# A change to a kernel

A Trainium2 kernel in raw Bass. Each change is traced through the code before it is run; then its result is given, and at the end why.

## The inputs

The reference program's inputs, by name, type and shape:

~~~text
L0_attn_x: float32 [4, 512, 128]
L0_attn_Wq: float32 [128, 128]
L0_attn_Wk: float32 [8, 128]
L0_attn_Wv: float32 [8, 128]
L0_attn_Wf: float32 [128, 128]
L0_attn_bf: float32 [128]
L0_ffn_gate_kernel: float32 [128, 16]
L0_ffn_gate_bias: float32 [16]
L0_ffn_w_gate: float32 [16, 128, 64]
L0_ffn_w_up: float32 [16, 128, 64]
L0_ffn_w_down: float32 [16, 64, 128]
L0_ffn_sw_gate: float32 [128, 128]
L0_ffn_sw_up: float32 [128, 128]
L0_ffn_sw_down: float32 [128, 128]
~~~

## The kernel

This version passes the check below. Parts that the changes do not touch are left out, as marked.

~~~python
from contextlib import ExitStack
import concourse.bass as bass
from concourse import mybir
ALU = mybir.AluOpType
ACT = mybir.ActivationFunctionType
AX = mybir.AxisListType
F32 = mybir.dt.float32
F32R = mybir.dt.float32r
P = 128
NB, SEQ, D = 4, 512, 128
NT = SEQ // P
E, M = 16, 64
CH = E * M // P + 1
NP2 = CH - 1
GROUPS, TOP_GROUPS, TOP_K, ROUTE_SCALE = 4, 2, 4, 2.5
# ... lines 16 to 22 stand in the diff
G4 = 4
NG = NB * G4
B32, B64 = SEQ // 32, SEQ // 64
W32, W64 = 96, 128
# ... lines 27 to 32 stand in the diff
PASS = NB * CH
SLOTS = PASS + DOWN_LAG
FFN1, ATTN, FFN2 = 0, 1, 2
# ... lines 36 to 62 stand in the diff
XA_STATS = {(FFN1, 19): 0, (FFN1, 30): 1, (ATTN, 1): 2, (ATTN, 5): 3}
XA_NORM = {(FFN1, 20): 0, (FFN1, 31): 1, (ATTN, 2): 2, (ATTN, 6): 3}
XA_COLUMNS = {(FFN1, 22): 0, (ATTN, 0): 1, (ATTN, 4): 2, (ATTN, 8): 3}
Q_PROJ = {(FFN1, 24): 0, (ATTN, 1): 1, (ATTN, 5): 2, (ATTN, 9): 3}
KV_PROJ = {(FFN1, 25): 0, (ATTN, 1): 1, (ATTN, 5): 2, (ATTN, 9): 3}
# ... lines 68 to 74 stand in the diff
def chunks(kind, s, lag):
    if kind == ATTN:
        return []
    first = PASS if kind == FFN2 else 0
    def slot(n):
        return n - first + lag + (FIRST_DELAY[n] if lag and n < len(FIRST_DELAY) else 0)
# ... lines 81 to 87 stand in the diff
        def sb(name, shape, dt=F32):
            return ctx.enter_context(nc.sbuf_tensor(name, shape, dt))
        def ps(name, shape):
            return ctx.enter_context(nc.psum_tensor(name, shape, F32))
        def sem(name):
            return ctx.enter_context(nc.semaphore(name))
        X = sb("X", [P, NB, NT, D])
        wg_hi, wg_lo = sb("wg_hi", [P, CH * P], F32R), sb("wg_lo", [P, CH * P], F32R)
        wu_hi, wu_lo = sb("wu_hi", [P, CH * P], F32R), sb("wu_lo", [P, CH * P], F32R)
        wd_sb = sb("wd_sb", [P, CH * D])
        gk_raw = sb("gk_raw", [P, E])
        gk_parts = sb("gk_parts", [P, 2, E], F32R)
# ... lines 100 to 108 stand in the diff
        zeros = sb("zeros", [2 * PARTS, 2 * PAD])
        stats, mv = sb("stats", [P, NT, 6]), sb("mv", [P, NT, 2])
        var_eps, rstd = sb("var_eps", [P, NT]), sb("rstd", [P, NT])
        minus_mean, shift = sb("minus_mean", [P, NT]), sb("shift", [P, NT])
        xn = sb("xn", [P, NT, D])
        xt_hi, xt_lo = sb("xt_hi", [P, 2, SEQ], F32R), sb("xt_lo", [P, 2, SEQ], F32R)
        r_exp, r_logit_lo, r_logit = sb("r_exp", [P, NT, E]), sb("r_logit_lo", [P, NT, E]), sb("r_logit", [P, NT, E])
        r_den, r_score, r_choice = sb("r_den", [P, NT, E]), sb("r_score", [P, NT, E]), sb("r_choice", [P, NT, E])
# ... lines 117 to 126 left out
        comb = sb("comb", [P, NT, 32])
        comb_t = sb("comb_t", [E, SEQ])
# ... lines 129 to 138 left out
        v_one = sb("v_one", [P, 2, B64, 32])
# ... lines 140 to 146 left out
        max_t = sb("max_t", [P, 2, 32])
        probs = sb("probs", [P, 2, 4, SEQ])
# ... lines 149 to 155 stand in the diff
        pG, pU = ps("pG", [P, 2, SEQ]), ps("pU", [P, 2, SEQ])
        pY = ps("pY", [P, 2, SEQ])
        p0, p1 = ps("p0", [P, SEQ]), ps("p1", [P, SEQ])
        comb_dram = nc.dram_tensor("comb_dram", (2, E, SEQ), F32, kind="Internal").ap()
        q_dram = nc.dram_tensor("q_dram", (2, NH, PARTS, SEQ), F32, kind="Internal").ap()
# ... lines 161 to 165 left out
        x_in = [sem(f"x_in{b}") for b in range(NB)]
        wg_in, wu_in, wd_in = ([sem(f"{w}_in{i}") for i in range(3)] for w in ("wg", "wu", "wd"))
        ident_in_done, gk_in, route_in, attn_w_in, out_done = (
            sem(n) for n in ("ident_in_done", "gk_in", "route_in", "attn_w_in", "out_done"))
        rows_moved, rows_in, pads_in = sem("rows_moved"), sem("rows_in"), sem("pads_in")
        zeroed, diag_zeroed, pads_zeroed, v_zeroed = (
            sem(n) for n in ("zeroed", "diag_zeroed", "pads_zeroed", "v_zeroed"))
# ... lines 173 to 179 stand in the diff
        logits_psum, logits_lo_done, logits_done = sem("logits_psum"), sem("logits_lo_done"), sem("logits_done")
        gate_exp_done, route_step = sem("gate_exp_done"), sem("route_step")
        comb_psum, comb_t_done, comb_stored = sem("comb_psum"), sem("comb_t_done"), sem("comb_stored")
        c_in = [sem(f"c_in{e}") for e in range(CRING)]
        g_psum, u_psum, silu_done, gu_done = sem("g_psum"), sem("u_psum"), sem("silu_done"), sem("gu_done")
        hid_done, down_done = sem("hid_done"), sem("down_done")
        y_copied, y_back, x_added = sem("y_copied"), sem("y_back"), sem("x_added")
        astats_done, amv_done, aeps_done, arstd_done, acentred_done, axn_done = (
            sem(n) for n in ("astats_done", "amv_done", "aeps_done", "arstd_done", "acentred_done", "axn_done"))
        xa_psum, xa_hi_done, xa_lo_done = sem("xa_psum"), sem("xa_hi_done"), sem("xa_lo_done")
        q_psum, q_hi_done, q_lo_done = sem("q_psum"), sem("q_hi_done"), sem("q_lo_done")
        kv_psum, k_hi_done, k_lo_done, v_cols_done, v_psum, v_done = (
            sem(n) for n in ("kv_psum", "k_hi_done", "k_lo_done", "v_cols_done", "v_psum", "v_done"))
        q_stored, k_stored = sem("q_stored"), sem("k_stored")
        q_stage_in, q_rep_done = sem("q_stage_in"), sem("q_rep_done")
        k_diag_in = [sem(f"k_diag_in{i}") for i in range(2)]
        q_t_in = [sem(f"q_t_in{i}") for i in range(2)]
        m_in = [sem(f"m_in{i}") for i in range(2)]
        k_t_in = [sem(f"k_t_in{i}") for i in range(G4)]
        s_psum, max_done, m_hi_done, m_lo_done, m_t_done = (
            sem(n) for n in ("s_psum", "max_done", "m_hi_done", "m_lo_done", "m_t_done"))
        st_psum, exp_done, pv_psum, o_copied, back_psum = (
            sem(n) for n in ("st_psum", "exp_done", "pv_psum", "o_copied", "back_psum"))
        o_inv_done, o_norm_done, ot_psum, ot_copied, attn_psum, attn_added = (
            sem(n) for n in ("o_inv_done", "o_norm_done", "ot_psum", "ot_copied", "attn_psum", "attn_added"))
        def wait(eng, s, n):
            if n > 0:
                eng.wait_ge(s, n)
# ... lines 208 to 211 left out
        def _(sp):
            x_t = x.rearrange("(u t p) d -> u p t d", p=P, t=NT)
            out_t = out.rearrange("(u t p) d -> u p t d", p=P, t=NT)
            sp.dma_start(X[:, 0], x_t[0]).then_inc(x_in[0], 16)
            sp.dma_start(gk_raw[:], gk).then_inc(gk_in, 16)
            sp.dma_start(ident[:], ident_in).then_inc(ident_in_done, 16)
            for i in range(3):
                sp.dma_start(third(wg_raw, i), third(wg, i)).then_inc(wg_in[i], 16)
                sp.dma_start(third(wu_raw, i), third(wu, i)).then_inc(wu_in[i], 16)
                if i == 0:
                    sp.dma_start(gbias_sb[:], gbias).then_inc(route_in, 16)
                    sp.dma_start(tri[:], tri_in).then_inc(route_in, 16)
                    sp.dma_start(X[:, 1], x_t[1]).then_inc(x_in[1], 16)
            for i in range(3):
                sp.dma_start(third(wd_sb, i), third(wd, i)).then_inc(wd_in[i], 16)
            def combine_weights(r):
                sp.wait_ge(comb_t_done, r + 1)
                sp.dma_start(comb_dram[r % 2], comb_t[:]).then_inc(comb_stored, 16)
                sp.wait_ge(comb_stored, 16 * (r + 1))
                for e in range(NP2):
                    if r > 0:
                        sp.wait_ge(hid_done, hids(CH * (r - 1) + e))
                    sp.dma_start(c_all[:, e], comb_dram[r % 2, 2 * e:2 * e + 2].unsqueeze(0)
                                 .to_broadcast([M, 2, SEQ])).then_inc(c_in[e], 16)
            def store_q(a):
# ... lines 237 to 241 left out
                sp.dma_start(dst[:, 0:HD], q_hi[:].bitcast(F32)).then_inc(q_stored, 16)
                sp.dma_start(dst[:, HD:2 * HD], q_hi[:].bitcast(F32)).then_inc(q_stored, 16)
                sp.wait_ge(q_lo_done, a + 1)
                sp.dma_start(dst[:, 2 * HD:3 * HD], q_lo[:].bitcast(F32)).then_inc(q_stored, 16)
            def store_k(a):
                dst = k_dram[a % 2, :, PAD:PAD + SEQ]
                if a >= 2:
                    sp.wait_ge(k_t_in[G4 - 1], 16 * (a - 1))
                sp.wait_ge(k_hi_done, a + 1)
                sp.dma_start(dst[0:HD], k_hi[:].bitcast(F32)).then_inc(k_stored, 16)
                sp.dma_start(dst[2 * HD:3 * HD], k_hi[:].bitcast(F32)).then_inc(k_stored, 16)
                sp.wait_ge(k_lo_done, a + 1)
                sp.dma_start(dst[HD:2 * HD], k_lo[:].bitcast(F32)).then_inc(k_stored, 16)
            def load_k_diag(a, h):
                sp.wait_ge(k_stored, 48 * (a + 1))
                if a > 0:
                    sp.wait_ge(s_psum, 2 * (G4 * (a - 1) + 2 * h + 2))
# ... lines 259 to 262 left out
            def load_q_stage(a):
                sp.wait_ge(q_stored, 48 * (a + 1))
                wait(sp, q_rep_done, 2 * a)
                rows = q_dram[a % 2].rearrange("(c j) r t -> j r c t", j=4)
                for j in range(4):
                    sp.dma_start(q_stage[PARTS * j:PARTS * (j + 1)].bitcast(F32), rows[j]).then_inc(q_stage_in, 16)
# ... lines 269 to 275 left out
            def load_k_t(a, g):
                sp.wait_ge(k_stored, 48 * (a + 1))
                if a > 0:
                    sp.wait_ge(st_psum, 4 * (G4 * (a - 1) + g + 1))
                sp.dma_start(k_t[0:PARTS, 2 * g:2 * g + 2].bitcast(F32),
                             windows(k_dram[a % 2], P * g, 2, 64, W64)).then_inc(k_t_in[g], 16)
            def store_out(b):
                sp.wait_ge(x_added, NB + b + 1)
                sp.dma_start(out_t[b], X[:, b]).then_inc(out_done, 16)
            combine_weights(0)
            for b in (2, 3):
                sp.dma_start(X[:, b], x_t[b]).then_inc(x_in[b], 16)
            combine_weights(1)
# ... lines 289 to 296 stand in the diff
            sp.dma_start(mask32_dram, mask32_in).then_inc(rows_moved, 16)
            sp.wait_ge(rows_moved, 4 * 16)
            sp.wait_ge(pads_zeroed, 1)
            k_all = k_dram.rearrange("u r t -> (u r) t")
            sp.dma_start(windows(k_all, 0, 2, PAD + SEQ, PAD), zeros[:].rearrange("p (s k) -> p s k", s=2))\
                .then_inc(pads_in, 16)
            for kind, lo, hi in ((0, 0, 1), (1, 1, B64 - 1), (2, B64 - 1, B64)):
                sp.dma_start(k_t[PARTS:KQ, lo:hi].bitcast(F32),
                             krows_dram[:, kind:kind + 1].to_broadcast([KQ - PARTS, hi - lo, W64])).then_inc(rows_in, 16)
            for h in range(2):
                sp.dma_start(q_t[PARTS:KQ - 2, h].bitcast(F32).rearrange("p n (b q) -> p (n b) q", q=64),
                             qrows_dram.unsqueeze(1).to_broadcast([KQ - 2 - PARTS, 2 * NH, 64])).then_inc(rows_in, 16)
            combine_weights(2)
            sp.wait_ge(diag_zeroed, 1)
            sp.dma_start(q_rep[4 * PARTS:P].bitcast(F32).rearrange("p h b c q -> p (h b c) q"),
                         eye32_dram.unsqueeze(1).to_broadcast([32, 4 * B32, 32])).then_inc(rows_in, 16)
            for h in range(2):
                rows = k_diag[4 * PARTS:P, h].bitcast(F32).rearrange("p b j k -> p (b j) k")
# ... lines 315 to 361 left out
            for h in range(2):
                sp.wait_ge(x_added, UNITS + h)
                tiles = slice(h * NT // 2, (h + 1) * NT // 2)
                sp.dma_start(out_t[NB - 1][:, tiles], X[:, NB - 1, tiles]).then_inc(out_done, 16)
            sp.wait_ge(out_done, 16 * (NB + 1))
        @block.gpsimd
        def _(pool):
# ... lines 369 to 372 left out
            pool.memset(comb[:], 0.0).then_inc(zeroed, 1)
            def rstd_of(r):
                pool.wait_ge(mv_done, NT * (r + 1))
                pool.tensor_tensor(var_eps[:], mv[:, :, 1], eps[:], ALU.add).then_inc(eps_done, 1)
                wait(pool, xn_done, NT * r)
# ... lines 378 to 383 left out
            def normalize_attention(a):
                pool.wait_ge(amv_done, NT * (a + 1))
                pool.tensor_tensor(avar_eps[:], amv[:, :, 1], eps[:], ALU.add).then_inc(aeps_done, 1)
                wait(pool, xa_psum, a)
                pool.tensor_tensor(axn[:], X[:, a], amv[:, :, 0:1].to_broadcast([P, NT, D]), ALU.subtract)\
# ... lines 389 to 393 left out
                pool.tensor_tensor(axn[:], axn[:], arstd[:].unsqueeze(2).to_broadcast([P, NT, D]), ALU.mult)\
                    .then_inc(axn_done, 1)
            def hid(n):
                pool.wait_ge(gu_done, n + 1)
# ... lines 398 to 403 stand in the diff
                for part in range(2):
                    pool.dma_start(q_t[KQ - 2 + part:KQ - 1 + part, n % 2].bitcast(F32)
                                   .rearrange("p h t -> p (h t)").rearrange("p (r q) -> p r q", q=32),
                                   max_t[part:P:2, n % 2]).then_inc(m_in[n % 2], 16)
            def spread_q(a, h):
                pool.wait_ge(q_stage_in, 64 * (a + 1))
                if a > 0:
                    pool.wait_ge(s_psum, 2 * (G4 * (a - 1) + 2 * h + 2))
# ... lines 412 to 416 left out
            pool.memset(zeros[:], 0.0).then_inc(pads_zeroed, 1)
            pool.memset(k_diag[:].bitcast(F32), 0.0).then_inc(diag_zeroed, 1)
            pool.memset(v_one[:], 0.0).then_inc(zeroed, 1)
            pool.wait_ge(zeroed, 6)
            pool.memset(v_one[:, :, :, HD:HD + 1], 1.0).then_inc(zeroed, 1)
            for i in (1, 2):
                pool.wait_ge(w_hi_done, 2 * i + 1)
                pool.tensor_tensor(third(wg_lo, i), third(wg_raw, i), third(wg_hi, i).bitcast(F32), ALU.subtract)\
                    .then_inc(w_lo_pool, 1)
            for slot in TIMELINE:
                kind, t = slot
                if slot in X_STATS:
                    rstd_of(X_STATS[slot])
# ... lines 430 to 439 stand in the diff
        def _(act):
            def normalize(r):
                act.wait_ge(shift_done, r + 1)
                wait(act, xt_psum, r)
                for t in range(NT):
                    act.activation(xn[:, t], X[:, r % NB, t], ACT.Identity, bias=shift[:, t:t + 1],
                                   scale=rstd[:, t:t + 1]).then_inc(xn_done, 1)
            def columns_hi(r):
                act.wait_ge(xt_psum, r + 1)
                wait(act, u_psum, CH * (r - 1))
                act.activation(xt_hi[:, r % 2], p0[:], ACT.Copy).then_inc(xt_hi_done, 1)
            def logits_lo(r):
                act.wait_ge(logits_psum, r + 1)
                act.activation(r_logit_lo[:], p0[:, 0:NT * 2 * E].rearrange("p (t h e) -> p t h e", t=NT, h=2)
                               [:, :, 1, :], ACT.Copy).then_inc(logits_lo_done, 1)
            def gate_exp(r):
                act.wait_ge(logits_done, r + 1)
                act.activation(r_exp[:], r_logit[:], ACT.Exp, scale=-1.0).then_inc(gate_exp_done, 1)
# ... lines 458 to 464 stand in the diff
                act.activation(ring[:, n % RING], pG[:, n % 2], ACT.Silu).then_inc(silu_done, 1)
            def copy_y(u):
                act.wait_ge(down_done, CH * (u + 1))
# ... lines 468 to 478 stand in the diff
                act.wait_ge(xa_psum, a + 1)
                wait(act, kv_psum, a)
                act.activation(xa_hi[:], p0[:], ACT.Copy).then_inc(xa_hi_done, 1)
            def q_high(a):
                act.wait_ge(q_psum, a + 1)
                wait(act, q_stored, 48 * a)
                act.activation(q_hi[:], p0[:], ACT.Copy).then_inc(q_hi_done, 1)
            def kv_high(a):
                act.wait_ge(kv_psum, a + 1)
                wait(act, k_stored, 48 * a)
                act.activation(k_hi[:], p0[0:HD, :], ACT.Copy).then_inc(k_hi_done, 1)
                wait(act, v_psum, a)
                act.activation(v_cols[32:64, PAD:PAD + SEQ], p0[32:64, :], ACT.Copy).then_inc(v_cols_done, 1)
            def exps(n, i):
                act.wait_ge(st_psum, 4 * n + i + 1)
                wait(act, pv_psum, n - 1)
                act.activation(probs[:, n % 2, i], pU[:, i % 2], ACT.Exp).then_inc(exp_done, 1)
# ... lines 496 to 506 stand in the diff
            normalize(0)
            def weights_hi(i):
                act.wait_ge(wg_in[i], 16)
                act.activation(third(wg_hi, i), third(wg_raw, i), ACT.Copy).then_inc(w_hi_done, 1)
                act.wait_ge(wu_in[i], 16)
                act.activation(third(wu_hi, i), third(wu_raw, i), ACT.Copy).then_inc(w_hi_done, 1)
# ... lines 513 to 518 left out
            for slot in TIMELINE:
# ... lines 520 to 530 left out
                if slot in X_COLUMNS:
                    columns_hi(X_COLUMNS[slot])
                if slot in LOGITS:
                    logits_lo(LOGITS[slot])
                    gate_exp(LOGITS[slot])
                if kind == ATTN and 0 <= t - 2 < NG:
                    exps(t - 2, 0)
# ... lines 538 to 548 stand in the diff
                    kv_high(KV_PROJ[slot])
                if slot in COMB:
                    combine_columns(COMB[slot])
            for h in range(2):
                cols = slice(h * SEQ // 2, (h + 1) * SEQ // 2)
                act.wait_ge(down_done, CH * UNITS)
                act.wait_ge(y_back, UNITS - 1)
                act.activation(y_sb[:, cols], pY[:, (UNITS - 1) % 2, cols], ACT.Copy).then_inc(y_copied, 1)
        @block.vector
        def _(dve):
            def layernorm(r):
# ... lines 560 to 566 stand in the diff
                wait(dve, shift_done, r)
                for t in range(NT):
                    dve.bn_aggr(mv[:, t], stats[:, t]).then_inc(mv_done, 1)
            def attention_layernorm(a):
                dve.wait_ge(x_added, a + 1)
                for t in range(NT):
                    dve.bn_stats(astats[:, t], X[:, a, t]).then_inc(astats_done, 1)
                dve.wait_ge(astats_done, NT * (a + 1))
                wait(dve, axn_done, a)
                for t in range(NT):
                    dve.bn_aggr(amv[:, t], astats[:, t]).then_inc(amv_done, 1)
# ... lines 578 to 581 left out
            def sum_logits(r):
                dve.wait_ge(logits_lo_done, r + 1)
                dve.tensor_tensor(r_logit[:], p0[:, 0:NT * 2 * E].rearrange("p (t h e) -> p t h e", t=NT, h=2)
                                  [:, :, 0, :], r_logit_lo[:], ALU.add).then_inc(logits_done, 1)
            def route(run, k):
# ... lines 587 to 643 left out
                elif k == 21:
                    wait(dve, comb_psum, run)
# ... lines 646 to 652 left out
            def add_ffn(u):
                dve.wait_ge(y_back, u + 1)
                slab = X[:, u % NB].rearrange("p t d -> p (t d)")
                dve.scalar_tensor_tensor(slab, p1[:], 0.5, slab, ALU.mult, ALU.add).then_inc(x_added, 1)
            def attention_weights_lo():
                dve.wait_ge(attn_hi_done, 1)
# ... lines 659 to 667 stand in the diff
            def q_low(a):
                dve.wait_ge(q_hi_done, a + 1)
                dve.tensor_tensor(q_lo[:], p0[:], q_hi[:].bitcast(F32), ALU.subtract).then_inc(q_lo_done, 1)
            def k_low(a):
                dve.wait_ge(v_cols_done, a + 1)
                dve.tensor_tensor(k_lo[:], p0[0:HD, :], k_hi[:].bitcast(F32), ALU.subtract).then_inc(k_lo_done, 1)
            def v_rows(a):
                dve.wait_ge(v_psum, a + 1)
                wait(dve, pv_psum, G4 * (a - 1))
                dve.tensor_copy(v_one[:, a % 2, :, 0:HD], p0[:, 0:B64 * 32].rearrange("p (i d) -> p i d", d=32)
                                [:, :, 0:HD]).then_inc(v_done, 1)
            def negated_max(n, h):
                dve.wait_ge(s_psum, 2 * n + h + 1)
                wait(dve, m_lo_done, n)
# ... lines 682 to 684 left out
            def max_columns(n):
                dve.wait_ge(max_done, 2 * n + 2)
                wait(dve, m_t_done, n)
                dve.tensor_copy(max_parts[:, :, :, 0].bitcast(F32R), neg_max[:]).then_inc(m_hi_done, 1)
                dve.wait_ge(m_hi_done, n + 1)
                dve.tensor_tensor(max_parts[:, :, :, 1], neg_max[:], max_parts[:, :, :, 0], ALU.subtract)\
                    .then_inc(m_lo_done, 1)
                dve.wait_ge(m_lo_done, n + 1)
                wait(dve, m_in[n % 2], 32 * (n // 2))
                dve.transpose(max_t[:, n % 2], max_parts[:].rearrange("p j b h -> p (j b h)")).then_inc(m_t_done, 1)
            def output_rows(n):
                back = pY[:, 1].rearrange("p (s r) -> p s r", r=32)
                dve.wait_ge(back_psum, n + 1)
                dve.reciprocal(o_inv[:], back[:, :, HD]).then_inc(o_inv_done, 1)
                dve.wait_ge(o_inv_done, n + 1)
# ... lines 700 to 709 stand in the diff
            dve.wait_ge(gk_hi_done, 1)
            dve.tensor_tensor(gk_parts[:, 1], gk_raw[:], gk_parts[:, 0].bitcast(F32), ALU.subtract)\
                .then_inc(gk_lo_done, 1)
            dve.wait_ge(w_hi_done, 1)
            dve.tensor_tensor(third(wg_lo, 0), third(wg_raw, 0), third(wg_hi, 0).bitcast(F32), ALU.subtract)\
# ... lines 715 to 717 left out
            dve.tensor_tensor(third(wu_lo, 0), third(wu_raw, 0), third(wu_hi, 0).bitcast(F32), ALU.subtract)\
                .then_inc(w_lo_dve, 1)
            sum_logits(0)
            dve.wait_ge(zeroed, 5)
# ... lines 722 to 728 stand in the diff
                for n in chunks(kind, t, 0):
                    gu(n)
                if kind == FFN1 and t in (0, 1):
                    dve.wait_ge(w_hi_done, 4 + 2 * t)
                    dve.tensor_tensor(third(wu_lo, t + 1), third(wu_raw, t + 1), third(wu_hi, t + 1).bitcast(F32),
# ... lines 734 to 740 stand in the diff
                if slot in LOGITS:
# ... lines 742 to 748 stand in the diff
                if slot in XA_COLUMNS:
                    attention_columns_lo(XA_COLUMNS[slot])
                if slot in Q_PROJ:
                    q_low(Q_PROJ[slot])
                if kind == ATTN and 0 <= t - 4 < NG:
                    output_rows(t - 4)
                if kind == ATTN and t < NG:
                    negated_max(t, 1)
                    max_columns(t)
                if slot in KV_PROJ:
                    k_low(KV_PROJ[slot])
                if slot == (FFN1, 27):
# ... lines 761 to 768 stand in the diff
                dve.scalar_tensor_tensor(tiles, (p0, p1)[h][:, 0:SEQ // 2], 0.5, tiles, ALU.mult, ALU.add)\
                    .then_inc(x_added, 1)
        @block.tensor
        def _(pe):
            def three(dst, w_hi, w_lo, x_hi, x_lo):
                pe.matmul(dst, w_hi, x_hi, start=True, stop=False)
                pe.matmul(dst, w_lo, x_hi, start=False, stop=False)
                return pe.matmul(dst, w_hi, x_lo, start=False, stop=True)
# ... lines 777 to 785 stand in the diff
                    ins = pe.transpose(p0[:, P * t:P * (t + 1)], xn[:, t], ident[:])
                ins.then_inc(xt_psum, 1)
            def logits(r):
                pe.wait_ge(xt_hi_done, r + 1)
                pe.wait_ge(xt_lo_done, r + 1)
                for t in range(NT):
                    tok = slice(P * t, P * (t + 1))
                    dst = p0[:, 2 * E * t:2 * E * (t + 1)]
# ... lines 794 to 797 left out
            def combine_to_columns(r):
                pe.wait_ge(route_step, ROUTE_STEPS * (r + 1))
# ... lines 800 to 812 stand in the diff
                if e == 0:
                    pe.wait_ge(xt_hi_done, u + 1)
# ... lines 815 to 817 left out
                elif n in (3, 6):
                    pe.wait_ge(w_lo_pool, n // 3)
                if n == PASS:
                    pe.wait_ge(max_done, 2 * NG)
                wait(pe, silu_done, n - 1)
# ... lines 823 to 825 left out
            def up(n):
# ... lines 827 to 829 left out
                if n == PASS:
                    pe.wait_ge(exp_done, 4 * NG)
                wait(pe, gu_done, n - 1)
# ... lines 833 to 835 left out
            def down(n):
# ... lines 837 to 839 left out
                if e == 0:
                    wait(pe, y_copied, u - 1)
                    if u == 4:
                        pe.wait_ge(o_copied, NG)
                    if u == 5:
                        pe.wait_ge(o_norm_done, NG)
# ... lines 846 to 851 left out
            def y_to_rows(u):
                pe.wait_ge(y_copied, u + 1)
                if u == 3:
                    pe.wait_ge(x_added, 3)
                else:
                    pe.wait_ge(comb_t_done, u + 2)
                for t in range(NT):
                    cols = slice(P * t, P * (t + 1))
                    ins = pe.transpose(p1[:, cols], y_sb[:, cols], ident[:])
                ins.then_inc(y_back, 1)
            def attention_to_columns(a):
# ... lines 863 to 872 stand in the diff
            def q_proj(a):
# ... lines 874 to 877 left out
                three(p0[:], wq_hi[:], wq_lo[:], xa_hi[:], xa_lo[:]).then_inc(q_psum, 1)
            def kv_proj(a):
                pe.wait_ge(q_lo_done, a + 1)
                three(p0[:], wkv_hi[:], wkv_lo[:], xa_hi[:], xa_lo[:]).then_inc(kv_psum, 1)
# ... lines 882 to 890 left out
            def scores(n, h):
                a, g = divmod(n, G4)
                wait(pe, max_done, 2 * n + h)
# ... lines 894 to 905 left out
            def key_scores(n, i):
                a, g = divmod(n, G4)
                b, heads = divmod(i, 2)
# ... lines 909 to 913 left out
                    pe.wait_ge(gu_done, PASS)
# ... lines 915 to 934 stand in the diff
                if n == 0:
                    pe.wait_ge(y_copied, 4)
                for c in range(4):
                    ins = pe.transpose(pY[:, 1, P * c:P * (c + 1)], o_raw[:, P * c:P * (c + 1)], ident[:])
                ins.then_inc(back_psum, 1)
            def output_to_columns(n):
# ... lines 941 to 972 stand in the diff
            logits(0)
            for slot in TIMELINE:
# ... lines 975 to 978 left out
                if kind == ATTN and t < NG:
                    scores(t, 0)
                if slot in X_COLUMNS:
# ... lines 982 to 986 left out
                if slot in COMB and kind != ATTN:
                    combine_to_columns(COMB[slot])
# ... lines 989 to 993 left out
                    down(n)
                if kind == ATTN and 0 <= t - 2 < NG:
                    key_scores(t - 2, 0)
# ... lines 997 to 1019 stand in the diff
                pe.wait_ge(y_copied, UNITS + h)
                for t in range(NT // 2):
                    cols = slice(h * SEQ // 2 + P * t, h * SEQ // 2 + P * (t + 1))
                    ins = pe.transpose((p0, p1)[h][:, P * t:P * (t + 1)], y_sb[:, cols], ident[:])
                ins.then_inc(y_back, 1)
def kernel(**inputs):
    import numpy as np
    import concourse.bacc as bacc
    from concourse.bass_utils import run_bass_kernel_spmd
    def a(name):
        return np.asarray(inputs[name])
    def put(z):
        return np.ascontiguousarray(z)
    wg = np.concatenate([a("L0_ffn_w_gate").reshape(NP2, 2, D, M).transpose(2, 0, 3, 1).reshape(D, E * M),
                         a("L0_ffn_sw_gate")], 1)
    wu = np.concatenate([a("L0_ffn_w_up").reshape(NP2, 2, D, M).transpose(2, 0, 3, 1).reshape(D, E * M),
                         a("L0_ffn_sw_up")], 1)
    wd = np.concatenate([a("L0_ffn_w_down").reshape(NP2, 2, M, D).transpose(0, 2, 1, 3).reshape(NP2, P, D),
                         a("L0_ffn_sw_down")[None]], 0).transpose(1, 0, 2)
# ... lines 1039 to 1046 stand in the diff
        ok = (np.abs(q - k) <= WINDOW) & (k >= first_key) & (k < limit)
        return np.where(ok, 0.0, MASKED).astype(np.float32)
    mask32 = np.stack([band(32, W32, 0, W32), band(32, W32, -W32, W32), band(32, W32, -W32, 32)], 1)
    krows = np.zeros((KQ - PARTS, 3, W64), np.float32)
    krows[HD:HD + 64] = np.stack([band(64, W64, 0, W64), band(64, W64, -W64, W64), band(64, W64, -W64, 64)], 1)
# ... lines 1052 to 1065 stand in the diff
    nc = bacc.Bacc("TRN2", target_bir_lowering=False, num_devices=1)
    args = [nc.dram_tensor(n, z.shape, mybir.dt.from_np(z.dtype), kind="ExternalInput").ap()
            for n, z in arrays.items()]
    out = nc.dram_tensor("out", (NB * SEQ, D), F32, kind="ExternalOutput").ap()
    macaron(nc, *args, out)
    r = run_bass_kernel_spmd(nc, [arrays], core_ids=[0])
    return r.results[0]["out"].reshape(NB, SEQ, D)
~~~

## The check

Each version is built for the chip and then run in the instruction-level simulator with its race detector on. The run must end, and the outputs must be finite and agree with the reference within bounds. A version can fail by a data race, a semaphore race, a deadlock, NaN or inf, wrong values, a read of memory that it has not written, or a refusal by the build. The simulator fills memory that was never written with NaN and refuses most reads of bytes that still belong to an earlier tile. The race detector takes semaphore waits and drains, with what follows from them, as order. Queue order serves between TensorE's matmuls and transposes, except in the row-tile case below; on another engine it does not order a compute instruction's write after an earlier compute instruction's read, whatever the distance. It also counts as data races, when nothing orders them, two engines on one PSUM bank and 32-partition quadrant, reads included; two matmuls from different row tiles of one tiling mode into one bank and quadrant; and two Pool instructions in which different Q7 cores both read or both write the same 16 partitions, the cores being counted from each operand's start partition. A wait on an engine's compute instruction covers its earlier compute instructions. Most reads of SBUF or PSUM bytes last written under another tensor's name are refused, padding included.

## Change 1, to the kernel above

~~~diff
--- before.py
+++ after.py
@@ -16,7 +16,6 @@
 HD, WINDOW = 8, 32
 NH = D // HD
 EPS = 1e-5
-BR = P // 2 + 1
 UNITS = 2 * NB
 PICKED = -1e30
 MASKED = -2.0 ** 100
@@ -27,6 +26,7 @@
 PAD = 32
 KROW = SEQ + 2 * PAD
 PARTS = 3 * HD
+NQ = 4
 KQ = 98
 HID_LAG, DOWN_LAG = 3, 5
 RING, CRING = 8, 8
@@ -36,27 +36,28 @@
 def timeline():
     order = [(FFN1, s) for s in range(PASS)]
     late = [(FFN1, s) for s in range(PASS, SLOTS)]
-    for t in range(NG + 3):
+    for t in range(NG + 2):
         order.append((ATTN, t))
         order += late[2 * t:2 * t + 2]
-    order += [(FFN2, 0), (ATTN, NG + 3)]
-    order += [(FFN2, s) for s in range(1, SLOTS)]
+    for t in range(3):
+        order += [(FFN2, t), (ATTN, NG + 2 + t)]
+    order += [(FFN2, s) for s in range(3, SLOTS)]
     return order
 TIMELINE = timeline()
 X_STATS = {(FFN1, 0): 1, (FFN1, 7): 2, (FFN1, 16): 3, (ATTN, 9): 4, (ATTN, 14): 5, (FFN2, 7): 6, (FFN2, 16): 7}
-X_NORM = {(FFN1, 2): 1, (FFN1, 9): 2, (FFN1, 18): 3, (ATTN, 11): 4, (ATTN, 16): 5, (FFN2, 9): 6, (FFN2, 18): 7}
-X_COLUMNS = {(FFN1, 3): 1, (FFN1, 10): 2, (FFN1, 19): 3, (ATTN, 12): 4, (FFN2, 1): 5, (FFN2, 10): 6, (FFN2, 19): 7}
-LOGITS = {(FFN1, 4): 1, (FFN1, 11): 2, (FFN1, 20): 3, (ATTN, 13): 4, (FFN2, 2): 5, (FFN2, 11): 6, (FFN2, 20): 7}
+X_NORM = {(FFN1, 2): 1, (FFN1, 9): 2, (FFN1, 18): 3, (ATTN, 10): 4, (ATTN, 16): 5, (FFN2, 9): 6, (FFN2, 18): 7}
+X_COLUMNS = {(FFN1, 3): 1, (FFN1, 10): 2, (FFN1, 19): 3, (ATTN, 11): 4, (FFN2, 1): 5, (FFN2, 10): 6, (FFN2, 19): 7}
+LOGITS = {(FFN1, 4): 1, (FFN1, 11): 2, (FFN1, 20): 3, (ATTN, 12): 4, (FFN2, 2): 5, (FFN2, 11): 6, (FFN2, 20): 7}
 ROUTE_STEPS = 21
 ROUTE = {(FFN1, 0): (0, 0, 6), (FFN1, 1): (0, 6, 12), (FFN1, 2): (0, 12, 17), (FFN1, 3): (0, 17, 21),
          (FFN1, 5): (1, 0, 6), (FFN1, 6): (1, 6, 12), (FFN1, 7): (1, 12, 17), (FFN1, 8): (1, 17, 21),
-         (ATTN, 14): (4, 0, 7), (ATTN, 15): (4, 7, 14), (ATTN, 16): (4, 14, 21)}
+         (ATTN, 13): (4, 0, 7), (ATTN, 14): (4, 7, 14), (ATTN, 15): (4, 14, 21)}
 for _kind, _first in ((FFN1, 2), (FFN2, 5)):
     for _r in range(_first, _first + 2 + (_kind == FFN2)):
         _s = 3 + CH * (_r - _first) + (CH if _kind == FFN1 else 0)
         for _i, (_a, _b) in enumerate(((0, 4), (4, 8), (8, 12), (12, 16), (16, 21))):
             ROUTE[(_kind, _s + _i)] = (_r, _a, _b)
-COMB = {(FFN1, 4): 0, (FFN1, 9): 1, (FFN1, 17): 2, (FFN1, 26): 3, (ATTN, 17): 4, (FFN2, 8): 5, (FFN2, 17): 6,
+COMB = {(FFN1, 4): 0, (FFN1, 9): 1, (FFN1, 17): 2, (FFN1, 26): 3, (ATTN, 16): 4, (FFN2, 8): 5, (FFN2, 17): 6,
         (FFN2, 26): 7}
 Y_COPY = {(FFN1, 15): 0, (FFN1, 24): 1, (FFN1, 33): 2, (ATTN, 3): 3, (FFN2, 15): 4, (FFN2, 24): 5, (FFN2, 33): 6}
 Y_ROWS = {(FFN1, 16): 0, (FFN1, 25): 1, (FFN1, 34): 2, (ATTN, 3): 3, (FFN2, 16): 4, (FFN2, 25): 5, (FFN2, 34): 6}
@@ -68,7 +69,7 @@
 V_ROWS = {(FFN1, 27): 0, (ATTN, 2): 1, (ATTN, 6): 2, (ATTN, 10): 3}
 Q_SPREAD = {(FFN1, 32): (0, 0), (FFN1, 34): (0, 1), (ATTN, 3): (1, 0), (ATTN, 4): (1, 1), (ATTN, 7): (2, 0),
             (ATTN, 8): (2, 1), (ATTN, 11): (3, 0), (ATTN, 12): (3, 1)}
-PROJECT = {(ATTN, 7): 0, (ATTN, 11): 1, (ATTN, 15): 2, (ATTN, 19): 3}
+BIAS = {(FFN1, 33): 0, (ATTN, 1): 1, (ATTN, 5): 2, (ATTN, 9): 3}
 def hids(n):
     return sum(1 for m in range(n + 1) if m % CH < NP2)
 FIRST_DELAY = (3, 2, 2, 1, 1)
@@ -81,7 +82,7 @@
     return [n for n in range(first, first + PASS) if slot(n) == s]
 def windows(row, start, count, step, width):
     return bass.AP(tensor=row.tensor, offset=row.offset + start, ap=[list(row.ap[0]), [step, count], [1, width]])
-def macaron(nc, x, wg, wu, wd, gk, gbias, wq, wkv, wf, bias_in, ones_in, ident_in, tri_in, mask32_in, qrows_in,
+def macaron(nc, x, wg, wu, wd, gk, gbias, wq, wkv, wf, bias_in, ident_in, tri_in, mask32_in, qrows_in,
             krows_in, out):
     ctx = ExitStack()
     with ctx:
@@ -100,9 +101,8 @@
         gbias_sb = sb("gbias_sb", [P, E])
         wq_hi, wq_lo = sb("wq_hi", [P, D], F32R), sb("wq_lo", [P, D], F32R)
         wkv_hi, wkv_lo = sb("wkv_hi", [P, P], F32R), sb("wkv_lo", [P, P], F32R)
-        wf_sb = sb("wf_sb", [P, 2, D])
-        bias_raw, bias_parts = sb("bias_raw", [BR, D]), sb("bias_parts", [BR, D], F32R)
-        ones_raw, ones_rows = sb("ones_raw", [BR, P]), sb("ones_rows", [BR, P], F32R)
+        wf_sb = sb("wf_sb", [P, D])
+        bias_sb = sb("bias_sb", [P, D])
         ident = sb("ident", [P, P])
         tri = sb("tri", [P, GROUPS, GROUPS])
         half, eps, minus = sb("half", [P, NT]), sb("eps", [P, NT]), sb("minus", [P, NT])
@@ -149,7 +149,7 @@
         o_raw = sb("o_raw", [P, SEQ])
         o_inv = sb("o_inv", [P, 16])
         o_norm = sb("o_norm", [P, 16, HD])
-        o_t = sb("o_t", [P, G4, P])
+        o_t = sb("o_t", [P, NQ, P])
         raw = probs[:].rearrange("p a b t -> p (a b t)")
         wg_raw, wu_raw = (raw[:, i * CH * P:(i + 1) * CH * P] for i in range(2))
         wq_raw, wkv_raw, wq_scaled = (raw[:, 2 * CH * P + i * P:2 * CH * P + (i + 1) * P] for i in range(3))
@@ -173,7 +173,7 @@
         gk_hi_done, gk_lo_done = sem("gk_hi_done"), sem("gk_lo_done")
         w_hi_done, w_lo_dve, w_lo_pool = sem("w_hi_done"), sem("w_lo_dve"), sem("w_lo_pool")
         wq_scaled_done, attn_hi_done, attn_lo_done = sem("wq_scaled_done"), sem("attn_hi_done"), sem("attn_lo_done")
-        bias_hi_done, bias_lo_done = sem("bias_hi_done"), sem("bias_lo_done")
+        bias_added = sem("bias_added")
         stats_done, mv_done, eps_done, rstd_done, minus_done, shift_done, xn_done = (
             sem(n) for n in ("stats_done", "mv_done", "eps_done", "rstd_done", "minus_done", "shift_done", "xn_done"))
         xt_psum, xt_hi_done, xt_lo_done = sem("xt_psum"), sem("xt_hi_done"), sem("xt_lo_done")
@@ -289,8 +289,7 @@
             sp.dma_start(wq_raw, wq).then_inc(attn_w_in, 16)
             sp.dma_start(wkv_raw, wkv).then_inc(attn_w_in, 16)
             sp.dma_start(wf_sb[:], wf).then_inc(attn_w_in, 16)
-            sp.dma_start(bias_raw[:], bias_in).then_inc(attn_w_in, 16)
-            sp.dma_start(ones_raw[:], ones_in).then_inc(attn_w_in, 16)
+            sp.dma_start(bias_sb[:], bias_in).then_inc(attn_w_in, 16)
             sp.dma_start(krows_dram, krows_in).then_inc(rows_moved, 16)
             sp.dma_start(qrows_dram, qrows_in).then_inc(rows_moved, 16)
             sp.dma_start(eye32_dram, ident_in[0:32, 0:32]).then_inc(rows_moved, 16)
@@ -398,6 +397,11 @@
                 pool.wait_ge(c_in[n % CH], 16 * (n // CH + 1))
                 pool.tensor_tensor(ring[:, n % RING], ring[:, n % RING], c_all[:, n % CH], ALU.mult)\
                     .then_inc(hid_done, 1)
+            def add_bias(a):
+                pool.wait_ge(axn_done, a + 1)
+                pool.wait_ge(attn_w_in, 4 * 16)
+                pool.tensor_tensor(X[:, a], X[:, a], bias_sb[:].unsqueeze(1).to_broadcast([P, NT, D]), ALU.add)\
+                    .then_inc(bias_added, 1)
             def max_rows(n):
                 pool.wait_ge(m_t_done, n + 1)
                 wait(pool, st_psum, 4 * (n - 1))
@@ -430,10 +434,12 @@
                 for n in chunks(kind, t, HID_LAG):
                     if n % CH < NP2:
                         hid(n)
+                if kind == ATTN and 1 <= t <= NG:
+                    max_rows(t - 1)
                 if slot in XA_NORM:
                     normalize_attention(XA_NORM[slot])
-                if kind == ATTN and 1 <= t <= NG:
-                    max_rows(t - 1)
+                if slot in BIAS:
+                    add_bias(BIAS[slot])
                 if slot in Q_SPREAD:
                     spread_q(*Q_SPREAD[slot])
         @block.scalar
@@ -458,7 +464,7 @@
             def combine_columns(r):
                 act.wait_ge(comb_psum, r + 1)
                 wait(act, comb_stored, 16 * r)
-                act.activation(comb_t[:], p1[0:E, :], ACT.Copy).then_inc(comb_t_done, 1)
+                act.activation(comb_t[:], (p0 if r == NB else p1)[0:E, :], ACT.Copy).then_inc(comb_t_done, 1)
             def silu(n):
                 act.wait_ge(g_psum, n + 1)
                 wait(act, down_done, n - RING + 1)
@@ -468,11 +474,9 @@
                 wait(act, y_back, u)
                 act.activation(y_sb[:], pY[:, u % 2], ACT.Copy).then_inc(y_copied, 1)
             def attention_weights():
-                act.wait_ge(attn_w_in, 5 * 16)
+                act.wait_ge(attn_w_in, 4 * 16)
                 act.mul(wq_scaled, wq_raw, float(HD) ** -0.5).then_inc(wq_scaled_done, 1)
                 act.activation(wkv_hi[:], wkv_raw, ACT.Copy).then_inc(attn_hi_done, 1)
-                act.activation(bias_parts[:], bias_raw[:], ACT.Copy).then_inc(bias_hi_done, 1)
-                act.activation(ones_rows[:], ones_raw[:], ACT.Copy).then_inc(bias_hi_done, 1)
                 act.wait_ge(wq_scaled_done, 1)
                 act.activation(wq_hi[:], wq_scaled, ACT.Copy).then_inc(attn_hi_done, 1)
             def attention_columns(a):
@@ -496,11 +500,12 @@
             def copy_o(n):
                 act.wait_ge(pv_psum, n + 1)
                 wait(act, back_psum, n)
-                act.activation(o_raw[:], pY[:, 0], ACT.Copy).then_inc(o_copied, 1)
+                act.activation(o_raw[:].rearrange("p (h b q) -> p b h q", b=2, q=64),
+                               pY[:, 0].rearrange("p (b h q) -> p b h q", b=2, q=64), ACT.Copy).then_inc(o_copied, 1)
             def output_columns(n):
                 act.wait_ge(ot_psum, n + 1)
-                wait(act, attn_psum, n // G4)
-                act.activation(o_t[:, n % G4], p1[:, 0:P], ACT.Copy).then_inc(ot_copied, 1)
+                wait(act, attn_psum, n - NQ + 1)
+                act.activation(o_t[:, n % NQ], p1[:, P * (n % 2):P * (n % 2 + 1)], ACT.Copy).then_inc(ot_copied, 1)
             act.wait_ge(gk_in, 16)
             act.activation(gk_parts[:, 0], gk_raw[:], ACT.Copy).then_inc(gk_hi_done, 1)
             act.wait_ge(x_in[0], 16)
@@ -538,11 +543,11 @@
                     exps(t - 2, 1)
                 if slot in Q_PROJ:
                     q_high(Q_PROJ[slot])
-                if kind == ATTN and 0 <= t - 3 < NG:
-                    copy_o(t - 3)
                 if kind == ATTN and 0 <= t - 2 < NG:
                     exps(t - 2, 2)
                     exps(t - 2, 3)
+                if kind == ATTN and 0 <= t - 3 < NG:
+                    copy_o(t - 3)
                 if kind == ATTN and 0 <= t - 4 < NG:
                     output_columns(t - 4)
                 if slot in KV_PROJ:
@@ -560,7 +565,7 @@
                 if r < NB:
                     dve.wait_ge(x_in[r], 16)
                 else:
-                    dve.wait_ge(attn_added, r - NB + 1)
+                    dve.wait_ge(attn_added, G4 * (r - NB + 1))
                 for t in range(NT):
                     dve.bn_stats(stats[:, t], X[:, r % NB, t]).then_inc(stats_done, 1)
                 dve.wait_ge(stats_done, NT * (r + 1))
@@ -659,9 +664,6 @@
                 dve.tensor_tensor(wkv_lo[:], wkv_raw, wkv_hi[:].bitcast(F32), ALU.subtract).then_inc(attn_lo_done, 1)
                 dve.wait_ge(attn_hi_done, 2)
                 dve.tensor_tensor(wq_lo[:], wq_scaled, wq_hi[:].bitcast(F32), ALU.subtract).then_inc(attn_lo_done, 1)
-                dve.wait_ge(bias_hi_done, 1)
-                dve.tensor_tensor(bias_parts[BR - 1:BR, :], bias_raw[BR - 1:BR, :],
-                                  bias_parts[BR - 1:BR, :].bitcast(F32), ALU.subtract).then_inc(bias_lo_done, 1)
             def attention_columns_lo(a):
                 dve.wait_ge(xa_hi_done, a + 1)
                 dve.tensor_tensor(xa_lo[:], p0[:], xa_hi[:].bitcast(F32), ALU.subtract).then_inc(xa_lo_done, 1)
@@ -700,10 +702,12 @@
                 wait(dve, ot_psum, n)
                 dve.tensor_tensor(o_norm[:], back[:, :, 0:HD], o_inv[:].unsqueeze(2).to_broadcast([P, 16, HD]),
                                   ALU.mult).then_inc(o_norm_done, 1)
-            def add_attention(a):
-                slab = X[:, a].rearrange("p t d -> p (t d)")
-                dve.wait_ge(attn_psum, a + 1)
-                dve.tensor_tensor(slab, p0[:], slab, ALU.add).then_inc(attn_added, 1)
+            def add_attention(n):
+                a, g = divmod(n, G4)
+                dve.wait_ge(attn_psum, n + 1)
+                dve.wait_ge(bias_added, a + 1)
+                dve.tensor_tensor(X[:, a, g], p1[:, P * (2 + n % 2):P * (3 + n % 2)], X[:, a, g], ALU.add)\
+                    .then_inc(attn_added, 1)
             dve.memset(v_cols[32:64, 0:PAD], 0.0).then_inc(v_zeroed, 1)
             dve.memset(v_cols[32:64, PAD + SEQ:KROW], 0.0).then_inc(v_zeroed, 1)
             layernorm(0)
@@ -722,7 +726,7 @@
             dve.wait_ge(route_in, 32)
             for slot in TIMELINE:
                 kind, t = slot
-                if slot in ROUTE:
+                if slot in ROUTE and kind != ATTN:
                     r, lo, hi = ROUTE[slot]
                     for k in range(lo + 1, hi + 1):
                         route(r, k)
@@ -734,7 +738,7 @@
                                       ALU.subtract).then_inc(w_lo_dve, 1)
                 if kind == ATTN and t < NG:
                     negated_max(t, 0)
-                if slot in X_STATS:
+                if slot in X_STATS and kind != ATTN:
                     layernorm(X_STATS[slot])
                 if slot in X_COLUMNS:
                     columns_lo(X_COLUMNS[slot])
@@ -742,7 +746,7 @@
                     sum_logits(LOGITS[slot])
                 if slot == (FFN1, 18):
                     attention_weights_lo()
-                if slot in XA_STATS:
+                if slot in XA_STATS and kind != ATTN:
                     attention_layernorm(XA_STATS[slot])
                 if slot in Y_ROWS:
                     add_ffn(Y_ROWS[slot])
@@ -761,8 +765,17 @@
                     dve.wait_ge(zeroed, 7)
                 if slot in V_ROWS:
                     v_rows(V_ROWS[slot])
-                if slot in PROJECT:
-                    add_attention(PROJECT[slot])
+                if kind == ATTN and 0 <= t - 5 < NG:
+                    add_attention(t - 5)
+                if kind == ATTN:
+                    if slot in X_STATS:
+                        layernorm(X_STATS[slot])
+                    if slot in XA_STATS:
+                        attention_layernorm(XA_STATS[slot])
+                    if slot in ROUTE:
+                        r, lo, hi = ROUTE[slot]
+                        for k in range(lo + 1, hi + 1):
+                            route(r, k)
             for h in range(2):
                 tiles = X[:, NB - 1, h * NT // 2:(h + 1) * NT // 2].rearrange("p t d -> p (t d)")
                 dve.wait_ge(y_back, UNITS + h)
@@ -777,9 +790,9 @@
             def columns(r):
                 pe.wait_ge(xn_done, NT * (r + 1))
                 if r == 4:
-                    pe.wait_ge(attn_added, 2)
+                    pe.wait_ge(v_done, NB)
                 elif r == 5:
-                    pe.wait_ge(attn_added, 4)
+                    pe.wait_ge(comb_t_done, 5)
                 else:
                     wait(pe, logits_done, r)
                 for t in range(NT):
@@ -800,13 +813,13 @@
                 if r == 1:
                     pe.wait_ge(comb_t_done, 1)
                 elif r == 4:
-                    pe.wait_ge(ot_copied, 14)
+                    pe.wait_ge(logits_done, 5)
                 elif r == 5:
-                    pe.wait_ge(ot_copied, NG)
+                    pe.wait_ge(attn_added, NG)
                 else:
                     wait(pe, x_added, r - 1)
                 for t in range(NT):
-                    ins = pe.transpose(p1[0:32, P * t:P * (t + 1)], comb[:, t], ident[:])
+                    ins = pe.transpose((p0 if r == NB else p1)[0:32, P * t:P * (t + 1)], comb[:, t], ident[:])
                 ins.then_inc(comb_psum, 1)
             def gate(n):
                 u, e = divmod(n, CH)
@@ -863,10 +876,8 @@
                 pe.wait_ge(axn_done, a + 1)
                 if a == 0:
                     pe.wait_ge(logits_done, NB)
-                elif a < 3:
+                else:
                     pe.wait_ge(v_done, a)
-                else:
-                    pe.wait_ge(attn_added, 1)
                 for t in range(NT):
                     ins = pe.transpose(p0[:, P * t:P * (t + 1)], axn[:, t], ident[:])
                 ins.then_inc(xa_psum, 1)
@@ -915,20 +926,21 @@
                 wait(pe, exp_done, 4 * n + i - 1)
                 pe.matmul(pU[:, i % 2], k_t[:, 2 * g + b], q_t[:, n % 2, 8 * heads:8 * heads + 8, 64 * b:64 * (b + 1)],
                           start=True, stop=True).then_inc(st_psum, 1)
-            def weighted_values(n):
+            def weighted_values(n, b):
                 a, g = divmod(n, G4)
-                pe.wait_ge(exp_done, 4 * n + 4)
-                wait(pe, o_copied, n)
-                if n == 0:
-                    pe.wait_ge(y_copied, 3)
-                if g == 0:
-                    pe.wait_ge(v_done, a + 1)
-                for b in range(2):
-                    for j in range(4):
-                        ins = pe.matmul(pY[32 * j:32 * j + 32, 0, 256 * b:256 * (b + 1)], v_one[:, a % 2, 2 * g + b],
-                                        probs[:, n % 2, 2 * b + j // 2, 256 * (j % 2):256 * (j % 2 + 1)],
-                                        start=True, stop=True)
-                ins.then_inc(pv_psum, 1)
+                if b == 0:
+                    pe.wait_ge(exp_done, 4 * n + 4)
+                    wait(pe, o_copied, n)
+                    if n == 0:
+                        pe.wait_ge(y_copied, 3)
+                    if g == 0:
+                        pe.wait_ge(v_done, a + 1)
+                for j in range(4):
+                    ins = pe.matmul(pY[32 * j:32 * j + 32, 0, 256 * b:256 * (b + 1)], v_one[:, a % 2, 2 * g + b],
+                                    probs[:, n % 2, 2 * b + j // 2, 256 * (j % 2):256 * (j % 2 + 1)],
+                                    start=True, stop=True)
+                if b == 1:
+                    ins.then_inc(pv_psum, 1)
             def output_to_rows(n):
                 pe.wait_ge(o_copied, n + 1)
                 wait(pe, o_norm_done, n)
@@ -941,32 +953,14 @@
                 pe.wait_ge(o_norm_done, n + 1)
                 if n == 0:
                     pe.wait_ge(x_added, 4)
-                elif n == 14:
-                    pe.wait_ge(comb_t_done, 5)
-                else:
-                    pe.wait_ge(ot_copied, n)
-                pe.transpose(p1[:, 0:P], o_norm[:].rearrange("p s d -> p (s d)"), ident[:]).then_inc(ot_psum, 1)
-            def project(a):
-                pe.wait_ge(ot_copied, G4 * (a + 1))
-                if a == 0:
-                    pe.wait_ge(v_done, 3)
-                    pe.wait_ge(bias_hi_done, 2)
-                    pe.wait_ge(bias_lo_done, 1)
-                elif a == 1:
-                    pe.wait_ge(v_done, 4)
-                elif a == 2:
-                    pe.wait_ge(logits_done, 5)
-                else:
-                    pe.wait_ge(attn_added, 3)
-                pe.matmul(p0[:].rearrange("p (t d) -> p t d", d=D), ones_rows[:],
-                          bias_parts[:].unsqueeze(1).to_broadcast([BR, NT, D]), start=True, stop=False)
-                for g in range(G4):
-                    for i in range(2):
-                        for b in range(2):
-                            rows = slice(64 * b, 64 * (b + 1))
-                            ins = pe.matmul(p0[rows, P * g:P * (g + 1)], o_t[rows, g, 64 * i:64 * (i + 1)],
-                                            wf_sb[rows, i], start=False, stop=g == G4 - 1 and i == 1)
-                ins.then_inc(attn_psum, 1)
+                wait(pe, ot_copied, n - 1)
+                pe.transpose(p1[:, P * (n % 2):P * (n % 2 + 1)], o_norm[:].rearrange("p s d -> p (s d)"), ident[:])\
+                    .then_inc(ot_psum, 1)
+            def project(n):
+                pe.wait_ge(ot_copied, n + 1)
+                wait(pe, attn_added, n - 1)
+                pe.matmul(p1[:, P * (2 + n % 2):P * (3 + n % 2)], o_t[:, n % NQ], wf_sb[:], start=True, stop=True)\
+                    .then_inc(attn_psum, 1)
             pe.wait_ge(ident_in_done, 16)
             columns(0)
             pe.wait_ge(gk_lo_done, 1)
@@ -997,23 +991,25 @@
                     key_scores(t - 2, 1)
                 if kind == ATTN and 0 <= t - 4 < NG:
                     output_to_rows(t - 4)
+                if kind == ATTN and 0 <= t - 3 < NG:
+                    weighted_values(t - 3, 0)
                 if kind == ATTN and t < NG:
                     scores(t, 1)
                 if kind == ATTN and 0 <= t - 3 < NG:
-                    weighted_values(t - 3)
+                    weighted_values(t - 3, 1)
                 if kind == ATTN and 0 <= t - 2 < NG:
                     key_scores(t - 2, 2)
                     key_scores(t - 2, 3)
                 if slot in KV_PROJ:
                     kv_proj(KV_PROJ[slot])
+                if kind == ATTN and 0 <= t - 5 < NG:
+                    project(t - 5)
                 if kind == ATTN and 0 <= t - 4 < NG:
                     output_to_columns(t - 4)
                 if slot in COMB and kind == ATTN:
                     combine_to_columns(COMB[slot])
                 if slot in V_ROWS:
                     v_to_rows(V_ROWS[slot])
-                if slot in PROJECT:
-                    project(PROJECT[slot])
             pe.wait_ge(logits_done, UNITS)
             pe.wait_ge(x_added, UNITS - 1)
             for h in range(2):
@@ -1039,8 +1035,7 @@
     wkv = np.zeros((D, P), np.float32)
     wkv[:, 0:HD] = a("L0_attn_Wk").T
     wkv[:, 32:32 + HD] = a("L0_attn_Wv").T
-    wf = a("L0_attn_Wf").T.reshape(4, 2, 2, HD, D).transpose(1, 0, 3, 2, 4).reshape(P // 2, 2, D)
-    wf = np.concatenate([wf, wf], 0)
+    wf = a("L0_attn_Wf").T.reshape(4, 4, HD, D).transpose(1, 0, 2, 3).reshape(D, D)
     def band(queries, width, first_key, limit):
         q = np.arange(queries)[:, None]
         k = np.arange(width)[None, :] - WINDOW
@@ -1052,14 +1047,12 @@
     krows[HD + 64:] = 1.0
     qrows = np.zeros((KQ - 2 - PARTS, 64), np.float32)
     qrows[HD:] = np.eye(64)
-    ones = np.zeros((BR, P), np.float32)
-    ones[[0, BR - 1]] = 1.0
     tri = np.broadcast_to(np.tril(np.ones((GROUPS, GROUPS), np.float32), -1), (P, GROUPS, GROUPS))
     arrays = {
         "x": put(a("L0_attn_x").reshape(NB * SEQ, D)), "wg": put(wg), "wu": put(wu), "wd": put(wd.reshape(P, CH * D)),
         "gk": put(a("L0_ffn_gate_kernel")), "gbias": put(np.broadcast_to(a("L0_ffn_gate_bias"), (P, E))),
         "wq": put(a("L0_attn_Wq").T), "wkv": wkv, "wf": put(wf),
-        "bias_in": put(np.broadcast_to(a("L0_attn_bf"), (BR, D))), "ones_in": ones,
+        "bias_in": put(np.broadcast_to(a("L0_attn_bf"), (P, D))),
         "ident_in": np.eye(P, dtype=np.float32), "tri_in": put(tri), "mask32_in": put(mask32), "qrows_in": qrows,
         "krows_in": krows,
     }
~~~

### Trace

1. Hunks in order.
- Constants: `BR` goes, `NQ = 4` comes. The timeline runs ATTN 0..17 with late FFN1 slots, then FFN2 0, ATTN 18, FFN2 1, ATTN 19, FFN2 2, ATTN 20. Stage maps for r=4 move; `PROJECT` goes, `BIAS` comes.
- Buffers: `wf_sb` becomes [P, D]; `bias_sb` replaces the bias and ones tensors; `o_t` is [P, NQ, P].
- Semaphores: `bias_added` replaces `bias_hi_done` and `bias_lo_done`.
- SP: four `attn_w_in` loads instead of five.
- Pool: `add_bias` writes `X[:, a]`; `max_rows` moves before `normalize_attention`.
- ACT: `combine_columns` reads p0 for r=4; `copy_o` permutes and moves after `exps(t-2, 3)`; `output_columns` reads alternating p1 columns.
- DVE: `layernorm` counts `attn_added` by 4; `add_attention(n)` handles one 128-column piece from p1; ATTN-time statistics and routing move to the slot's end.
- PE: `columns` and `combine_to_columns` get new waits; `weighted_values` is halved; `output_to_columns` and `project` both write p1, one group per trip.
- Host: `wf` and `bias_in` take new shapes.

2. Weights and bias. The loads of `wq_raw`, `wkv_raw`, `wf_sb` and `bias_sb` total 64, matching `4 * 16` in `attention_weights` and in `add_bias`. `wf_sb` is [128, 128] and the host `wf` is (D, D); `bias_sb` is [128, 128] and `bias_in` is (P, D). Both are written in full before use. The removed semaphores `bias_hi_done` and `bias_lo_done` lose their waits in `project` and in `attention_weights_lo` as well. Closed.

3. Does `add_bias` race with readers of `X[:, a]`? It waits `axn_done >= a + 1`, the last normalization step. That step follows `amv_done`, which follows the DVE `bn_stats` reads of `X[:, a]`. `add_attention` waits `bias_added >= a + 1` before touching the same bytes. Pool reads and writes SBUF only, so the operands are legal. Closed by `dve.wait_ge(bias_added, a + 1)`.

4. Counts of `attn_added`. For r=4, `layernorm` waits for 4, meaning adds 0..3. Add n runs in DVE slot t = n + 5, so add 3 runs in slot 8 and add 4 in slot 9. X_STATS 4 stands at the end of slot 9, after add 4. For r=5 it waits for 8; add 7 is in slot 12 and X_STATS 5 in slot 14. No cycle within DVE.

5. p0 in the late part. `columns(4)` at ATTN 11 waits `v_done >= 4`, and V_ROWS 3 stands at ATTN 10. `combine_to_columns(4)` at ATTN 16 writes p0 after `logits_done >= 5`. `columns(5)` at FFN2 1 waits `comb_t_done >= 5`, which is the ACT read of p0. These close by their waits.

6. `weighted_values` split. Both halves write pY bank 0. The entry waits stay on b=0, and b=1 carries the `pv_psum` increment. `scores(t, 1)` between them only adds a wait on `max_done`. For slot t that needs `negated_max(t, 0)`, which DVE issues early in slot t, before `output_rows(t-4)`. No deadlock appears: `output_rows(t-4)` needs `output_to_rows(t-4)`, which PE issues earlier in the slot.

7. `copy_o` moved. It follows `exps(t-2, 3)`, which waits on `key_scores(t-2, 3)`. That stands after `weighted_values(t-3, 1)` on PE, and PE's next need of `o_copied` for t-3 is in slot t+1. No cycle. The permutation turns columns (b h q) into (h b q). A group of 128 columns then holds two heads with both query blocks, and after the back transpose the 64·b+q rows run over the group's 128 tokens in order. That agrees with `X[:, a, g]`.

8. p1, the new shared bank. `p1` is [128, 512] fp32, one 2 KiB bank per partition. `output_to_columns(n)` writes columns `P * (n % 2)` and ACT `output_columns(n)` reads them. `project(n)` writes columns `P * (2 + n % 2)` and DVE `add_attention(n)` reads them. The columns are disjoint, but all four accesses cover all four quadrants of one bank. The Trainium skill's PSUM page says that a different address in the same bank and quadrant still collides, reads against reads included. The question is whether the waits separate the engines.

9. First trip with both, slot 5. PE issues `project(0)`, which waits `ot_copied >= 1` and has no effective `attn_added` wait (n - 1 = -1). It writes p1[:, 256:384] and raises `attn_psum` to 1. The next PE instruction in the ATTN stream is `output_to_columns(1)`. Its lines are `pe.wait_ge(o_norm_done, n + 1)`, so 2, and `wait(pe, ot_copied, n - 1)`, which is 0 and skipped. It then writes p1[:, 128:256].

10. On DVE in slot 5, `output_rows(1)` raises `o_norm_done` to 2, then `negated_max(5, 1)` and `max_columns(5)` run, then `add_attention(0)`. The add waits `attn_psum >= 1` and `bias_added >= 1` and reads p1[:, 256:384]. `o_norm_done` = 2 is raised before the add, so PE's wait does not cover it. In the other direction, `attn_psum` = 1 comes from `project(0)`, before the transpose, so DVE's wait does not cover the transpose. Nothing orders `pe.transpose(p1[:, 128:256], ...)` against the DVE read of the same bank.

11. Could an earlier PE wait cover the add? `scores(5, 1)` waits `max_done >= 11`, which is `negated_max(5, 0)`, earlier on DVE than `add_attention(0)`. An earlier PE wait cannot cover it in any case: the add itself needs `project(0)`, the ATTN instruction just before the transpose. Only a wait between `project` and `output_to_columns` could separate them, and the printed loop and function have only those in step 9.

12. Same place, ACT. `output_columns(1)` waits `ot_psum >= 2` and reads p1[:, 128:256]. `add_attention(0)` may be reading p1 at that moment; ACT's waits are `ot_psum` and `attn_psum` at n - NQ + 1 = -2, and neither names the add. This is a second unordered pair on one bank.

13. Middle trip, slot 10: `project(5)` waits `attn_added >= 4`, adds 0..3. Add 4 ran in DVE slot 9, and `scores(10, 1)` waits `max_done >= 21`, the first maximum of DVE slot 10, which covers add 4. So that pair closes. `output_to_columns(6)` against add 5 is open as in step 10.

14. Last trips, from slot 16, have no `scores`. `project(11)` waits `attn_added >= 10`, so add 10 is not covered by that wait, and `ot_copied >= 12` leads back only to `output_rows(11)`, before add 10 on DVE. Another opening, though left-out `key_scores` lines stand between. It is not needed for the finding.

15. Is the first pair hidden by PE queue order? PE queue order alone does not order a TensorE instruction against another engine's, and the counterpart here is DVE. The data bytes being disjoint does not help, because the check counts the bank.

16. Weighing. Values and semaphore counts look consistent, and no cycle or unwritten read was found. The certain fault is the PE transpose into p1 against the DVE add from p1, first in slot 5, with the ACT/DVE read pair next to it. No printed wait separates them on any schedule. The forecast is a data race on PSUM bank p1.

Verdict before the run: it fails with a data race (chance of passing: 4 in 100).

### Result

The version failed with a data race.

~~~text
PsumBankConflict: PSUM bank conflict (core 0): DVE READ(p1) and the earlier Activation READ(p1) both use PSUM bank 7, partitions 0-31, and nothing orders them: the earlier instruction is Activation instruction #121 and engine DVE is only synchronized with Activation instructions through #117.
Prior Instruction I-1153 : ACT Activation wait:S[ot_psum]>=3 out=[dt.float32@o_t_set+256:[[512, 128], [1, 128]]] in=[dt.float32@p1_set:[[512, 128], [1, 128]], 0, 1, 0] func=ActivationFunctionType.Copy  update:S[ot_copied]++1
Current Instruction I-2129 : DVE TensorTensor wait:S[bias_added]>=1 out=[dt.float32@X_set+128:[[2048, 128], [1, 128]]] in=[dt.float32@p1_set+384:[[512, 128], [1, 128]], dt.float32@X_set+128:[[2048, 128], [1, 128]]] op=AluOpType.add  update:S[attn_added]++1
~~~

## Trying a fix

Step 12 found this pair one group earlier: `ot_psum>=3` marks `output_columns(2)`, and `p1_set+384` into `X_set+128` marks `add_attention(1)`, both slot 6. One turn order on p1 is needed, including `output_to_columns(1)` against `output_columns(0)` and `project(15)` against add 14.

~~~diff
--- before.py
+++ after.py
@@ -954,10 +954,10 @@
                 if n == 0:
                     pe.wait_ge(x_added, 4)
-                wait(pe, ot_copied, n - 1)
+                wait(pe, ot_copied, n)
                 pe.transpose(p1[:, P * (n % 2):P * (n % 2 + 1)], o_norm[:].rearrange("p s d -> p (s d)"), ident[:])\
                     .then_inc(ot_psum, 1)
             def project(n):
-                pe.wait_ge(ot_copied, n + 1)
-                wait(pe, attn_added, n - 1)
+                pe.wait_ge(ot_copied, min(n + 2, NG))
+                wait(pe, attn_added, n)
                 pe.matmul(p1[:, P * (2 + n % 2):P * (3 + n % 2)], o_t[:, n % NQ], wf_sb[:], start=True, stop=True)\
                     .then_inc(attn_psum, 1)
@@ -1003,8 +1003,8 @@
                 if slot in KV_PROJ:
                     kv_proj(KV_PROJ[slot])
+                if kind == ATTN and 0 <= t - 4 < NG:
+                    output_to_columns(t - 4)
                 if kind == ATTN and 0 <= t - 5 < NG:
                     project(t - 5)
-                if kind == ATTN and 0 <= t - 4 < NG:
-                    output_to_columns(t - 4)
                 if slot in COMB and kind == ATTN:
                     combine_to_columns(COMB[slot])
~~~

Each slot now runs transpose t-4, its ACT copy, `project(t - 5)`, then the add. The transpose's `o_norm_done` wait covers the previous slot's add, since `output_rows(t - 4)` follows it on DVE. Waiting for the same slot's add before the transpose would deadlock through `kv_high` and `k_low`; this order needs only ACT's copy, which precedes `kv_high`. The last group is capped by `min(n + 2, NG)`. The remaining risk is a hidden fault elsewhere in the large change. Chance of passing: 83 in 100.

The patched version passed the check.

The run confirms the reordered turns on p1; the patched version was not run on a chip. It cures the fault, and `project` gives up its start before the same slot's ACT copy. "One group earlier" is no race: `k_low(2)` orders slot 5. "including `output_to_columns(1)`" is false too: `key_scores(3, 2)` waits `exp_done >= 13`, raised after `output_columns(0)`. So `wait(pe, ot_copied, n)` adds nothing. `project(15)`'s wait was not tested alone.

## Why change 1 failed

The deciding rule, in the check and in the Trainium skill's PSUM bank rule (PSUM page), is that accesses by any two engines to one bank and quadrant conflict when nothing keeps them apart in time, reads included. Different columns of the bank order nothing.

Slot 5 was ordered by chance. `k_low(2)` stands before `add_attention(0)` on DVE and waits `v_cols_done >= 3`, which `kv_high(2)` raises after `output_columns(1)` on ACT. Slot 6 has no such wait. There `v_rows(2)` waits `v_psum >= 3`, which covers PE's transpose and ACT's work up to `exps(4, 1)`, but not the later copy out of p1. That left the two reads unordered.

The passing kernel projected into p0, so the add never read p1.

A chip would be at risk too: the skill page measured ScalarE and VectorE reads of one bank and quadrant, overlapped in time, raising the error and returning wrong data. This kernel on a chip: not run.

The trace in hindsight. Step 8's shared bank and the kind of pair in step 12 decided it, but in the wrong slot.

Steps 10, 12 and 16 are false for slot 5: "Nothing orders", "may be reading p1 at that moment", "second unordered pair", "first in slot 5", "No printed wait separates them". The wait of `k_low(2)` before `add_attention(0)` orders both pairs.

Step 11, "Only a wait between", is false for the same reason: the order came from the DVE side.

Step 13, "is open", is false: `v_rows(3)` waits `v_psum >= 4`, and PE's `v_to_rows(3)` follows `output_to_columns(6)`. The ACT/DVE pair of that slot is another matter.

Step 7, "holds two heads", is false: `copy_o` gives each 128-column group one `h`, which is one head in each of the four 32-partition strips that `weighted_values` writes, four heads in all. Its token order holds.

Step 14's pair rested partly on left-out `key_scores` lines. The patched version lacks it: `project(11)` waits `attn_added >= 11`, which counts add 10.

To carry over. When a change puts two producer and consumer chains into one PSUM bank, check every engine pair in each slot, including waits that other work on the consuming engine supplies only in some slots.
